# A change to a kernel

A Trainium2 kernel in raw Bass. Each change is traced through the code before it is run; then its result is given, and at the end why.

## The inputs

From the reference program:

~~~python
kernel_name = 'mk_decoder_preln_d1_seqx_r4_030a76'
~~~

The reference program's inputs, by name, type and shape:

~~~text
x: float32 [8, 256, 256]
ctx_1024: float32 [8, 77, 256]
L0_attn_Wq: float32 [256, 256]
L0_attn_Wk: float32 [256, 256]
L0_attn_Wv: float32 [256, 256]
L0_attn_Wo: float32 [256, 256]
L0_xattn_Wq: float32 [256, 256]
L0_xattn_bq: float32 [256]
L0_xattn_Wk: float32 [256, 256]
L0_xattn_bk: float32 [256]
L0_xattn_Wv: float32 [256, 256]
L0_xattn_bv: float32 [256]
L0_xattn_Wo: float32 [256, 256]
L0_xattn_bo: float32 [256]
L0_ffn_w1: float32 [1024, 256]
L0_ffn_conv_w: float32 [1024, 1, 3]
L0_ffn_conv_b: float32 [1024]
L0_ffn_w2: float32 [256, 1024]
~~~

## The kernel

This version passes the check below. Parts that the changes do not touch are left out, as marked.

~~~python
from contextlib import ExitStack
import concourse.bass as bass
from concourse import mybir
ALU = mybir.AluOpType
ACT = mybir.ActivationFunctionType
AX = mybir.AxisListType
F32 = mybir.dt.float32
BF16 = mybir.dt.bfloat16
P = 128
NB, T, D = 8, 256, 256
TT = T // P
DK = D // P
NH, HD = 16, 16
NS = 77
# ... lines 15 to 17 left out
G = 4
NG = NH // G
CH = G * TT * T
SLOTS = 6
NORM = SLOTS * HD
KD = NORM + 6
KR = 2 * SLOTS
KM = NORM + 3
# ... lines 26 to 32 stand in the diff
TINY = 1e-16
RMAX = 1e6
ROUND = 12582912.0
EUSES = 24
F_USES = 9
def layer(nc, x, ctxT, wqk, wv, wo, xwq, xbq, xwkv, xbkv, xwo, xbo, w1, cw, cb, w2, ident_d, sums_d, qk_s, norm_s, rec_s, x_s, out):
    with ExitStack() as stack:
        def sb(name, shape, dt=F32):
            return stack.enter_context(nc.sbuf_tensor(name, shape, dt))
# ... lines 42 to 49 left out
        Wqk = sb("Wqk", [P, DK, 2 * D])
        Wv = sb("Wv", [P, DK, D])
# ... lines 52 to 54 left out
        XWo = sb("XWo", [P, DK, D])
        bqk = sb("bqk", [P, 2, DK])
        bv = sb("bv", [NS, D])
        bo = sb("bo", [P, D])
        W1 = sb("W1", [P, DK, FH], BF16)
        W2 = sb("W2", [P, NC, D], BF16)
# ... lines 61 to 65 left out
        XL = sb("XL", [P, TT, D])
        Bxn = sb("Bxn", [P, TT, D])
        BxnT = sb("BxnT", [P, DK, T])
        QK = sb("QK", [P, 2, DK, T])
        QKS = sb("QKS", [P, 2, 3, DK, T], BF16)
        N3 = sb("N3", [NROWS, 3, T])
        Nb = sb("Nb", [NROWS, T])
        N3s = sb("N3s", [NROWS, 3, 3, T], BF16)
# ... lines 74 to 81 stand in the diff
        S = sb("S", [P, 2, CH])
        OT = sb("OT", [P, NG, T])
        Z = sb("Z", [P, TT, D])
        RZ = sb("RZ", [P, TT, NH])
        XR = sb("XR", [P, TT, D])
        X1 = sb("X1", [P, TT, D])
        Exn = sb("Exn", [P, TT, D])
        place0 = sb("place0", [P, DK * T])
        ExnT = place0[:, :].rearrange("p (k t) -> p k t", k=DK)
        EZ = place0[:, :].rearrange("p (j l d) -> p j l d", j=G, l=8)
        CT = sb("CT", [P, DK, NS])
        place1 = sb("place1", [P, NG * T])
        XF = place1[:, 0:DK * (T + NSP)].rearrange("p (k t) -> p k t", k=DK)
        MF = place1[0:NH, 3 * T - 32:4 * T - 32]
        OX = place1[:, :].rearrange("p (l c) -> p l c", l=8)
        OXT = place1[:, 0:DK * T].rearrange("p (k t) -> p k t", k=DK)
        QXT = sb("QXT", [P, NH, T], BF16)
        EX = sb("EX", [NS, 2, G, T])
        FXn = sb("FXn", [P, TT, D])
# ... lines 101 to 124 left out
        pR = [ps("pR0"), ps("pR1")]
        pO, pB = ps("pO"), ps("pB")
# ... lines 127 to 131 left out
        x_loaded = sem("x_loaded")
        b_full, b_read, b_sq = sem("b_full"), sem("b_read"), sem("b_sq")
        b_h, b_sub, b_m, b_l = sem("b_h"), sem("b_sub"), sem("b_m"), sem("b_l")
        b_split, n_op, n_split, b_packs, v_put = sem("b_split"), sem("n_op"), sem("n_split"), sem("b_packs"), sem("v_put")
# ... lines 136 to 141 left out
        e_full, e_read = [sem("e_full0"), sem("e_full1")], [sem("e_read0"), sem("e_read1")]
        ct_loaded, e_x1b, e_h, e_sub, e_m, e_l = (sem(s) for s in ("ct_loaded", "e_x1b", "e_h", "e_sub", "e_m", "e_l"))
# ... lines 144 to 152 left out
        def due(count):
            return not isinstance(count, int) or count > 0
        def settle(eng):
            eng.sem_inc(passed, 1)
        N_CONST = 16 * 13
        PER = EUSES // 2
        U_T, U_Q, U_KV, U_MAX, U_NM, U_ST, U_PV, U_T1, U_T2, U_Y = 0, 1, 2, 3, 9, (10, 11, 12, 13, 15, 16, 17, 18), (14, 19), 20, 22, 23
        F_X, F_S, F_H, F_MT, F_Z, F_O = 0, 1, 2, 6, 7, 8
        def in_turn(count, n):
            return min(n + count, NB) if isinstance(n, int) else n + count
        def fills(n, u):
            return PER * n + u // 2 + 1
        def sp_constants(sp):
            for dst, src in ((ident[:, :], ident_d), (sums[:, :, :, :], sums_d),
                             (Wqk[:, :, :], wqk.rearrange("(k p) o -> p k o", p=P)),
# ... lines 168 to 179 left out
        def sp_load_x(sp, n):
            if due(2 * n):
                sp.wait_ge(ln_xn["B"], 2 * n)
                settle(sp)
            if due(B_USES * n):
# ... lines 185 to 191 stand in the diff
                sp.wait_ge(b_m, 2 * n + s + 1)
# ... lines 193 to 205 stand in the diff
                sp.wait_ge(a_D, NH * n)
                settle(sp)
            for s, (pack, slots) in enumerate(((QT, Q_SLOTS), (KT, K_SLOTS))):
                for i, part in enumerate(slots):
                    sp.dma_start(pack[i * HD:(i + 1) * HD, :, :], qk_s[s, part].rearrange("(h d) t -> d h t", d=HD)).then_inc(b_packs, 16)
            sp.wait_ge(n_split, 16 * (n + 1))
            settle(sp)
            for s, pack in enumerate((QT, KT)):
                sp.dma_start(pack[NORM + 3 * s:NORM + 3 * s + 3, :, :], norm_s[:, 32 * s:32 * s + NH, :]).then_inc(b_packs, 16)
# ... lines 215 to 223 stand in the diff
            if due(n):
                sp.wait_ge(a_x1, n)
                settle(sp)
            sp.dma_start(XR[:, :, :], x_v[n]).then_inc(x1_loaded, 16)
        def sp_load_ctx(sp, n):
            if due(PER * (n - 1) + U_KV // 2 + 1):
                sp.wait_ge(e_full[0], PER * (n - 1) + U_KV // 2 + 1)
                settle(sp)
            sp.dma_start(CT[:, :, :], ctxT[n].rearrange("(k p) s -> p k s", p=P)).then_inc(ct_loaded, 16)
        def sp_x_packs(sp, n):
            sp.wait_ge(e_h, n + 1)
            settle(sp)
            sp.wait_ge(e_m, n + 1)
            settle(sp)
            sp.wait_ge(e_l, n + 1)
            settle(sp)
            sp.dma_start(x_s.rearrange("i (k p) t -> p (i k) t", p=P), XS[:, :, :, :].rearrange("p i k t -> p (i k) t")).then_inc(e_split, 16)
            sp.wait_ge(e_split, 16 * (n + 1))
            settle(sp)
# ... lines 243 to 253 left out
        def sp_keep_x2(sp, n):
            sp.wait_ge(e_read[U_Y % 2], x2_made(n))
            settle(sp)
            if due(16 * n):
                sp.wait_ge(f_stored, 16 * n)
                settle(sp)
            sp.dma_start(X2F[:, :, :], X2[:, :, :]).then_inc(x2_kept, 16)
# ... lines 261 to 266 left out
        def dve_moments(v, s, n, ready, value):
            src, (st, mv, _, _) = ln_io[s][0], ln_sb[s]
            v.wait_ge(ready, value)
            for tt in range(TT):
                v.bn_stats(st[:, tt, :], src[:, tt, :]).then_inc(ln_st[s], 1)
            v.wait_ge(ln_st[s], 2 * (n + 1))
            settle(v)
            for tt in range(TT):
                v.bn_aggr(mv[:, tt, :], st[:, tt, :]).then_inc(ln_mo[s], 1)
        def pool_rstd(g, s, n):
            _, mv, ve, rs = ln_sb[s]
            g.wait_ge(ln_mo[s], 2 * (n + 1))
            settle(g)
            g.tensor_scalar(ve[:, :], mv[:, :, 1], EPS, None, ALU.add).then_inc(ln_ve[s], 1)
            g.wait_ge(ln_ve[s], n + 1)
            g.tensor_tensor(rs[:, :], ve[:, :], halves[:, :], ALU.pow).then_inc(ln_rs[s], 1)
        def dve_normalise(v, s, n):
            (src, dst), (_, mv, _, rs) = ln_io[s], ln_sb[s]
            v.wait_ge(ln_rs[s], n + 1)
            if s == "B":
                if due(B_USES * n):
                    v.wait_ge(b_full, B_USES * n)
            for tt in range(TT):
                v.tensor_scalar(dst[:, tt, :], src[:, tt, :], mv[:, tt, 0:1], rs[:, tt:tt + 1],
                                ALU.subtract, ALU.mult).then_inc(ln_xn[s], 1)
# ... lines 292 to 296 left out
        def pe_b_xT(pe, n):
            pe.wait_ge(ln_xn["B"], 2 * (n + 1))
            if due(B_USES * n):
                pe.wait_ge(b_read, B_USES * n)
            if due(N_OPS * n):
                pe.wait_ge(n_op, N_OPS * n)
# ... lines 303 to 318 stand in the diff
            for tt in range(TT):
                for k in range(DK):
                    last = pe.matmul(pB[:, tt * D:(tt + 1) * D], BxnT[:, k, tt * P:(tt + 1) * P], Wv[:, k, :], start=(k == 0), stop=(k == DK - 1))
            last.then_inc(b_full, 1)
        def pe_b_sums(pe, n):
            pe.wait_ge(b_read, B_USES * n + 4)
            for s, sq in enumerate((XL, Bxn)):
                for k in range(DK):
                    last = pe.matmul(pB[32 * s:32 * (s + 1), 0:T], sums[:, k, s, :], sq[:, k, :], start=(k == 0), stop=(k == DK - 1))
            last.then_inc(b_full, 1)
# ... lines 329 to 343 stand in the diff
                a.wait_ge(v_put, n)
            a.activation(Vn[:, :, :, :].rearrange("p t h d -> p (t h d)"), pB[:, :], ACT.Copy).then_inc(b_read, 1)
        def qk_rest(s):
            return QK[:, s].rearrange("p k t -> p (k t)")
        def qk_part(s, i):
            return QKS[:, s, i].rearrange("p k t -> p (k t)")
        def dve_split_h(v, n):
            for s in range(2):
                v.wait_ge(b_read, B_USES * n + 2 + s)
                if s == 0:
                    if due(32 * n):
                        v.wait_ge(b_split, 32 * n)
                v.tensor_copy(qk_part(s, 0), qk_rest(s)).then_inc(b_h, 1)
        def pool_split_rest(g, n):
            for s in range(2):
                g.wait_ge(b_h, 2 * n + 1 + s)
                g.tensor_tensor(qk_rest(s), qk_rest(s), qk_part(s, 0), ALU.subtract).then_inc(b_sub, 1)
# ... lines 361 to 364 left out
        def pool_split_l(g, n):
            for s in range(2):
                g.wait_ge(b_m, 2 * n + 1 + s)
                g.tensor_tensor(qk_part(s, 2), qk_rest(s), qk_part(s, 1), ALU.subtract).then_inc(b_l, 1)
        def dve_norm_terms(v, n):
            base = N_OPS * n
            v.wait_ge(b_full, B_USES * (n + 1))
            if due(base):
                v.wait_ge(n_op, base)
            v.tensor_copy(N3[:, 0, :], pB[0:NROWS, 0:T]).then_inc(n_op, 1)
            v.tensor_scalar(Nb[:, :], pB[0:NROWS, 0:T], -1.0, 1.0, ALU.mult, ALU.add).then_inc(b_read, 1)
            v.wait_ge(b_read, B_USES * (n + 1))
            v.tensor_scalar(N3[:, 1, :], Nb[:, :], TINY, None, ALU.max).then_inc(n_op, 1)
            v.tensor_scalar(N3[:, 2, :], Nb[:, :], -TINY, None, ALU.min).then_inc(n_op, 1)
            v.wait_ge(n_op, base + 3)
            v.reciprocal(N3[:, 1:3, :], N3[:, 1:3, :]).then_inc(n_op, 1)
            v.wait_ge(n_op, base + 4)
            for i, sign in ((1, ALU.is_ge), (2, ALU.is_lt)):
                v.scalar_tensor_tensor(out=N3[32:NROWS, i, :], in0=Nb[32:NROWS, :], scalar=0.0, in1=N3[32:NROWS, i, :],
                                       op0=sign, op1=ALU.mult).then_inc(n_op, 1)
            v.wait_ge(n_op, base + 6)
# ... lines 386 to 389 left out
            v.tensor_copy(part[0], full).then_inc(n_op, 1)
            v.wait_ge(n_op, base + 7)
            v.tensor_tensor(full, full, part[0], ALU.subtract).then_inc(n_op, 1)
            v.wait_ge(n_op, base + 8)
            v.tensor_copy(part[1], full).then_inc(n_op, 1)
            v.wait_ge(n_op, base + 9)
            v.tensor_tensor(part[2], full, part[1], ALU.subtract).then_inc(n_op, 1)
        def pe_scores(pe, n, h):
            if h == 0:
# ... lines 399 to 407 stand in the diff
            for kt in range(TT):
                last = pe.matmul(pD[h % 2][:, kt * T:(kt + 1) * T], KT[0:KD, h, kt * P:(kt + 1) * P], QT[0:KD, h, :], start=True, stop=True)
            last.then_inc(a_D, 1)
        def dve_u(v, n, h):
            v.wait_ge(a_R, NH * n + h + 1)
            if due(NH * n + h - 1):
                v.wait_ge(a_u, NH * n + h - 1)
            v.tensor_scalar(RM[:, h % 2, :], pR[h % 2][:, :], RMAX, None, ALU.min).then_inc(a_rm, 1)
            v.wait_ge(a_D, NH * n + h + 1)
            if h % G == 0:
                if due(NG * (n - 1) + h // G + 1):
                    v.wait_ge(a_pv, NG * (n - 1) + h // G + 1)
# ... lines 420 to 430 stand in the diff
            g.wait_ge(a_r, NG * n + c + 1)
            g.tensor_tensor(U[:, c, :], S[:, c % 2, :], U[:, c, :], ALU.add).then_inc(a_sum, 1)
        def act_weights(a, n, c):
            a.wait_ge(a_sum, NG * n + c + 1)
            a.activation(U[:, c, :], U[:, c, :], ACT.Ln).then_inc(a_ln, 1)
            a.wait_ge(a_ln, NG * n + c + 1)
            a.activation(U[:, c, :], U[:, c, :], ACT.Exp, scale=-2.0).then_inc(a_w, 1)
        def pool_put_v(g, n):
            g.wait_ge(b_read, B_USES * n + 4)
            if due(NG * n):
                g.wait_ge(a_pv, NG * n)
            settle(g)
# ... lines 443 to 445 left out
        def pe_pv(pe, n, c):
            pe.wait_ge(a_w, NG * n + c + 1)
# ... lines 448 to 451 left out
            if c >= 2:
                if due(NG * n + c - 1):
                    pe.wait_ge(a_ot, NG * n + c - 1)
# ... lines 455 to 460 left out
        def act_ot(a, n, c):
            a.wait_ge(a_pv, NG * n + c + 1)
# ... lines 463 to 465 left out
            a.activation(OT[:, c, :], pO[:, (c % 2) * T:(c % 2 + 1) * T], ACT.Copy).then_inc(a_ot, 1)
        def pe_back(pe, n, tt):
            pe.wait_ge(a_ot, NG * (n + 1))
            if due(2 * n + tt):
                pe.wait_ge(a_z, 2 * n + tt)
            for g in range(NG):
                last = pe.transpose(pO[:, g * P:(g + 1) * P], OT[:, g, tt * P:(tt + 1) * P], ident[:, :])
            last.then_inc(a_t1, 1)
        def dve_normed(v, n, tt):
            v.wait_ge(a_t1, 2 * n + tt + 1)
            o = pO[:, :].rearrange("p (h c) -> p h c", c=32)
            v.reciprocal(RZ[:, tt, :], o[:, :, HD]).then_inc(a_rec, 1)
            v.wait_ge(a_rec, 2 * n + tt + 1)
            v.tensor_tensor(Z[:, tt, :].rearrange("p (h d) -> p h d", d=HD), o[:, :, 0:HD],
                            RZ[:, tt, :].unsqueeze(2).broadcast_to([P, NH, HD]), ALU.mult).then_inc(a_z, 1)
        def pe_forth(pe, n):
            pe.wait_ge(a_z, 2 * (n + 1))
            pe_transpose_x(pe, pO, Z).then_inc(a_t2, 1)
        def act_zT(a, n):
            a.wait_ge(a_t2, n + 1)
            a.activation(OT[:, 0:DK, :].rearrange("p k t -> p (k t)"), pO[:, :], ACT.Copy).then_inc(a_zT, 1)
        def pe_y(pe, n):
            pe.wait_ge(a_zT, n + 1)
            for tt in range(TT):
                for k in range(DK):
                    last = pe.matmul(pO[:, tt * D:(tt + 1) * D], OT[:, k, tt * P:(tt + 1) * P], Wo[:, k, :], start=(k == 0), stop=(k == DK - 1))
            last.then_inc(a_y, 1)
        def dve_x1(v, n):
            v.wait_ge(x1_loaded, 16 * (n + 1))
            v.wait_ge(a_y, n + 1)
            if due(x2_made(n - 1)):
                v.wait_ge(e_read[U_Y % 2], x2_made(n - 1))
            v.tensor_tensor(X1[:, :, :].rearrange("p t d -> p (t d)"), pO[:, :], XR[:, :, :].rearrange("p t d -> p (t d)"), ALU.add).then_inc(a_x1, 1)
        MGROUPS = ((0, 6), (6, 12), (12, 16))
        def pe_e_xT(pe, n):
            pe.wait_ge(ln_xn["E"], 2 * (n + 1))
            if due(fills(n, U_T) - 1):
                pe.wait_ge(e_read[U_T % 2], fills(n, U_T) - 1)
            pe_transpose_x(pe, pE[0], Exn).then_inc(e_full[0], 1)
        def pe_e_proj(pe, n):
            pe.wait_ge(e_read[0], PER * n + 1)
            if due(fills(n, U_Q) - 1):
                pe.wait_ge(e_read[U_Q % 2], fills(n, U_Q) - 1)
# ... lines 509 to 513 left out
            if due(fills(n, U_KV) - 1):
                pe.wait_ge(e_read[U_KV % 2], fills(n, U_KV) - 1)
# ... lines 516 to 521 left out
        def act_e_xT(a, n):
            a.wait_ge(e_full[U_T % 2], fills(n, U_T))
            bank = pE[U_T % 2]
            a.activation(ExnT[:, :, :].rearrange("p k t -> p (k t)"), bank[:, :], ACT.Copy).then_inc(e_read[0], 1)
        def pool_x1b(g, n):
            g.wait_ge(ln_xn["E"], 2 * (n + 1))
# ... lines 528 to 530 left out
        def act_e_bias(a, n):
            a.wait_ge(e_full[U_Q % 2], fills(n, U_Q))
            bank = pE[U_Q % 2]
            for k in range(DK):
                a.activation(XF[:, k, 0:T], bank[:, k * T:(k + 1) * T], ACT.Identity, bias=bqk[:, 0, k:k + 1]).then_inc((e_bias, e_read[U_Q % 2])[k], 1)
        def dve_e_bias(v, n):
# ... lines 537 to 542 left out
            v.tensor_tensor(VX[:, :, 0:HD], bank[0:NS, D:2 * D].rearrange("p (h d) -> p h d", d=HD),
                            bv[:, :].rearrange("p (h d) -> p h d", d=HD), ALU.add).then_inc(e_vx, 1)
            v.tensor_tensor(XF[:, :, T:T + NS], bank[:, 0:DK * NSP].rearrange("p (k s) -> p k s", k=DK)[:, :, 0:NS],
                            bqk[:, 1, :].unsqueeze(2).broadcast_to([P, DK, NS]), ALU.add).then_inc(e_read[U_KV % 2], 1)
        XFn = XF[:, :, 0:T + NS]
        def xs(i):
            return XS[:, i, :, 0:T + NS]
        def dve_e_split(v, n):
            v.wait_ge(e_bias, n + 1)
            v.wait_ge(e_read[U_Q % 2], fills(n, U_Q))
            v.wait_ge(e_read[U_KV % 2], fills(n, U_KV))
# ... lines 554 to 568 stand in the diff
                tt, (h0, h1) = i // 3, MGROUPS[i % 3]
                u = U_MAX + i
                if due(fills(n, u) - 1):
                    pe.wait_ge(e_read[u % 2], fills(n, u) - 1)
# ... lines 573 to 575 left out
        def dve_e_max(v, n):
            if due(fills(n - 1, U_NM)):
                v.wait_ge(e_full[U_NM % 2], fills(n - 1, U_NM))
            for i in range(6):
# ... lines 580 to 582 left out
                v.tensor_reduce(NM[:, tt, h0:h1], bank[:, 0:(h1 - h0) * NS].rearrange("p (h s) -> p h s", s=NS),
                                AX.X, ALU.max, negate=True).then_inc(e_read[(U_MAX + i) % 2], 1)
        def pe_e_maxT(pe, n):
            pe.wait_ge(e_read[(U_MAX + 4) % 2], fills(n, U_MAX + 4))
            pe.wait_ge(e_read[(U_MAX + 5) % 2], fills(n, U_MAX + 5))
# ... lines 588 to 590 left out
        def dve_e_max_split(v, n):
# ... lines 592 to 597 left out
            v.tensor_copy(MF, bank[0:NH, 0:T]).then_inc(e_read[U_NM % 2], 1)
            v.wait_ge(e_read[U_NM % 2], fills(n, U_NM))
            v.tensor_copy(MS[:, 0, :], MF).then_inc(e_mp, 1)
            v.wait_ge(e_mp, 4 * n + 1)
            v.tensor_tensor(MF, MF, MS[:, 0, :], ALU.subtract).then_inc(e_mp, 1)
# ... lines 603 to 605 left out
            v.tensor_tensor(MS[:, 2, :], MF, MS[:, 1, :], ALU.subtract).then_inc(e_mp, 1)
        def pe_e_scores(pe, n, p):
# ... lines 608 to 610 left out
            if due(fills(n, u) - 1):
                pe.wait_ge(e_read[u % 2], fills(n, u) - 1)
# ... lines 613 to 644 left out
        def pe_e_back(pe, n, i):
            u = U_T1 + i
            if due(fills(n, u) - 1):
                pe.wait_ge(e_read[u % 2], fills(n, u) - 1)
            if i == 0:
                if due(PER * n + U_PV[1] // 2 + 1):
                    pe.wait_ge(e_read[U_PV[1] % 2], PER * n + U_PV[1] // 2 + 1)
            for l in range(4):
                last = pe.transpose(pE[u % 2][:, l * P:(l + 1) * P], OX[:, 4 * i + l, :], ident[:, :])
            last.then_inc(e_full[u % 2], 1)
        def dve_e_normed(v, n, i):
# ... lines 656 to 664 left out
            last.then_inc(e_read[u % 2], 1)
        def pe_e_forth(pe, n):
            u = U_T2
            if due(fills(n, u) - 1):
                pe.wait_ge(e_read[u % 2], fills(n, u) - 1)
            pe.wait_ge(e_read[U_T1 % 2], fills(n, U_T1))
            pe.wait_ge(e_read[(U_T1 + 1) % 2], fills(n, U_T1 + 1))
            for j in range(G):
                last = pe.transpose(pE[u % 2][:, j * P:(j + 1) * P], EZ[:, j].rearrange("p l d -> p (l d)"), ident[:, :])
            last.then_inc(e_full[u % 2], 1)
        def act_e_zT(a, n):
            u = U_T2
            a.wait_ge(e_full[u % 2], fills(n, u))
            for k in range(DK):
                dst = OXT[:, k, :].rearrange("p (g j a) -> p j g a", g=NG, j=G)
                src = pE[u % 2][:, :].rearrange("p (j b g a) -> p b j g a", j=G, b=DK, g=NG)[:, k]
                last = a.activation(dst, src, ACT.Copy)
            last.then_inc(e_read[u % 2], 1)
        def pe_e_y(pe, n):
            if due(fills(n, U_Y) - 1):
                pe.wait_ge(e_read[U_Y % 2], fills(n, U_Y) - 1)
            pe.wait_ge(e_read[U_T2 % 2], fills(n, U_T2))
            for tt in range(TT):
                for k in range(DK):
                    last = pe.matmul(pE[U_Y % 2][:, tt * D:(tt + 1) * D], OXT[:, k, tt * P:(tt + 1) * P], XWo[:, k, :], start=(k == 0), stop=(k == DK - 1))
            last.then_inc(e_full[U_Y % 2], 1)
        def dve_x2(v, n):
            v.wait_ge(e_full[U_Y % 2], fills(n, U_Y))
            bank = pE[U_Y % 2]
            v.wait_ge(e_x1b, n + 1)
            if due(16 * n):
                v.wait_ge(x2_kept, 16 * n)
            if due(2 * n):
                v.wait_ge(ln_xn["F"], 2 * n)
            v.tensor_tensor(X2[:, :, :].rearrange("p t d -> p (t d)"), bank[:, :], X1[:, :, :].rearrange("p t d -> p (t d)"), ALU.add).then_inc(e_read[U_Y % 2], 1)
# ... lines 700 to 707 left out
        def dve_f_quant(v, n):
            v.wait_ge(ln_xn["F"], 2 * (n + 1))
            v.tensor_reduce(am[:, 0, :], FXn[:, :, :], AX.X, ALU.max, apply_absolute_value=True).then_inc(f_am, 1)
            v.wait_ge(f_am, n + 1)
            dve_scale(v, n, 0)
            v.wait_ge(f_q, 8 * n + 4)
            for tt in range(TT):
                v.tensor_scalar(DG[:, tt, :], ident[:, :], iv[:, 0, tt:tt + 1], None, ALU.mult).then_inc(f_dg, 1)
            for tt in range(TT):
                v.tensor_scalar(FXn[:, tt, :], FXn[:, tt, :], sc[:, 0, tt:tt + 1], ROUND, ALU.mult, ALU.add).then_inc(f_t, 1)
        def pe_f_xT(pe, n):
# ... lines 719 to 725 stand in the diff
            a.wait_ge(f_full, F_USES * n + F_X + 1)
            a.activation(XQT[:, :, :].rearrange("p k t -> p (k t)"), pB[:, :], ACT.Identity, bias=minus_round[:, :]).then_inc(f_read, 1)
        def pe_f_spread(pe, n, u, dg):
# ... lines 729 to 731 left out
            pe.matmul(pB[:, 0:T], ones[:, :], DG[:, :, :], start=True, stop=True).then_inc(f_full, 1)
        def act_f_row(a, n, u, row):
            a.wait_ge(f_full, F_USES * n + u + 1)
            a.activation(row[:, :], pB[:, 0:T], ACT.Copy).then_inc(f_read, 1)
        def pe_f_h(pe, n, i):
# ... lines 737 to 741 left out
            for c in range(2 * i, 2 * i + 2):
                for k in range(DK):
                    last = pe.matmul(pB[:, (c % 2) * T:(c % 2 + 1) * T], W1[:, k, c * P:(c + 1) * P], XQT[:, k, :], start=(k == 0), stop=(k == DK - 1))
            last.then_inc(f_full, 1)
        def dve_f_h(v, n, i):
            v.wait_ge(f_read, F_USES * n + F_S + 1)
            v.wait_ge(f_full, F_USES * n + F_H + i + 1)
            if i == 0:
                v.memset(HC[:, :, 0:T + 2:T + 1], 0.0).then_inc(f_edge, 1)
            v.tensor_tensor(HC[:, 2 * i:2 * i + 2, 1:T + 1], pB[:, :].rearrange("p (c t) -> p c t", c=2),
                            srow[:, :].unsqueeze(1).broadcast_to([P, 2, T]), ALU.mult).then_inc(f_read, 1)
        def act_f_conv(a, n, i):
            a.wait_ge(f_read, F_USES * n + F_H + i + 1)
            for c in range(2 * i, 2 * i + 2):
                a.activation(Y[:, c, :], HC[:, c, 1:T + 1], ACT.Identity, bias=CB[:, c:c + 1], scale=CW[:, c, 1:2]).then_inc(f_c0, 1)
# ... lines 757 to 780 left out
        def dve_f_quant2(v, n):
            v.wait_ge(f_full, F_USES * n + F_MT + 1)
            v.tensor_reduce(am[:, 1, :], pB[:, 0:T].rearrange("p (t c) -> p t c", t=TT), AX.X, ALU.max).then_inc(f_read, 1)
# ... lines 784 to 793 left out
        def dve_f_zq(v, n):
            v.wait_ge(f_z, n + 1)
            v.tensor_scalar(ZQ[:, :, :].rearrange("p c t -> p (c t)"), Y[:, :, :].rearrange("p c t -> p (c t)"), ROUND, ROUND, ALU.add, ALU.subtract).then_inc(f_zq, 1)
        def pe_f_out(pe, n):
# ... lines 798 to 800 left out
            for tt in range(TT):
                for c in range(NC):
                    last = pe.matmul(pB[:, tt * D:(tt + 1) * D], ZQ[:, c, tt * P:(tt + 1) * P], W2[:, c, :], start=(c == 0), stop=(c == NC - 1))
            last.then_inc(f_full, 1)
        def dve_f_out(v, n):
            v.wait_ge(x2_kept, 16 * (n + 1))
            v.wait_ge(f_full, F_USES * n + F_O + 1)
            for tt in range(TT):
                v.scalar_tensor_tensor(out=X2F[:, tt, :], in0=pB[:, tt * D:(tt + 1) * D], scalar=iv[:, 1, tt:tt + 1],
                                       in1=X2F[:, tt, :], op0=ALU.mult, op1=ALU.add).then_inc((f_out, f_read)[tt], 1)
        def live(n):
            return not isinstance(n, int) or 0 <= n < NB
        block = stack.enter_context(nc.Block())
        @block.sync
        def _(sp):
            sp_constants(sp)
# ... lines 817 to 844 stand in the diff
        def _(g):
            g.memset(ones[:, :], 1.0).then_inc(c_set, 1)
            g.memset(halves[:, :], -0.5).then_inc(c_set, 1)
# ... lines 848 to 851 left out
                g.wait_ge(c_set, 4 + count)
                g.memset(block, value).then_inc(c_set, 1)
            g.wait_ge(c_set, 9)
# ... lines 855 to 876 stand in the diff
                    pool_sum(g, nA, 2)
                if live(nE):
                    pool_x1b(g, nE)
                if live(nA):
                    pool_sum(g, nA, 3)
                if live(nF):
# ... lines 883 to 893 stand in the diff
            a.wait_ge(consts, N_CONST)
# ... lines 895 to 924 stand in the diff
                for c in range(NG):
                    if live(nA):
# ... lines 927 to 929 left out
                    if live(nE):
                        for p in range(2 * c, 2 * c + 2):
                            act_e_exp(a, nE, p)
                        if c % 2 == 1:
# ... lines 934 to 948 stand in the diff
            v.wait_ge(wstage, 32)
            for i in range(2):
                v.tensor_reduce(wsum[:, i:i + 1], U[:, i, :], AX.X, ALU.add, apply_absolute_value=True).then_inc(w_abs, 1)
            v.wait_ge(w_tot, 1)
            v.tensor_scalar(wmean[:, :], pB[:, 0:2], 1.0 / (D * FH), 1e-5, ALU.mult, ALU.max).then_inc(w_mean, 1)
# ... lines 954 to 956 left out
            for i, w in ((0, W1[:, :, :].rearrange("p k o -> p (k o)")), (1, W2[:, :, :].rearrange("p k o -> p (k o)"))):
                v.tensor_scalar(S[:, i, :], U[:, i, :], wrec[:, i:i + 1], ROUND, ALU.mult, ALU.add).then_inc(w_q, 1)
                v.wait_ge(w_q, 3 * i + 1)
                v.tensor_scalar(S[:, i, :], S[:, i, :], ROUND, -1.0, ALU.subtract, ALU.max).then_inc(w_q, 1)
# ... lines 961 to 963 left out
            wk = Wqk[:, :, D:2 * D]
            v.tensor_scalar(wk, wk, -2.0, None, ALU.mult).then_inc(wk_scaled, 1)
            v.wait_ge(w_q, 6)
# ... lines 967 to 1000 stand in the diff
                        dve_f_h(v, nF, i)
                        dve_f_conv(v, nF, i - 1)
# ... lines 1003 to 1005 left out
                for c in range(NG):
                    if live(nB):
                        for h in range(G * c, G * c + G):
                            dve_u(v, nB, h)
                    if c == 1 and live(nF):
# ... lines 1011 to 1031 stand in the diff
            pe.wait_ge(c_set, 9)
            pe.wait_ge(w_abs, 2)
            pe.matmul(pB[:, 0:2], ones[:, :], wsum[:, :], start=True, stop=True).then_inc(w_tot, 1)
            pe.wait_ge(wk_scaled, 1)
            pe.wait_ge(w_mean, 1)
# ... lines 1037 to 1061 stand in the diff
                for c in range(NG):
                    if live(nA):
                        pe_pv(pe, nA, c)
                    for i in range(2):
                        if live(nE):
                            pe_e_scores(pe, nE, 2 * c + i)
                        if live(nB):
                            for h in range(G * c + 2 * i, G * c + 2 * i + 2):
                                pe_scores(pe, nB, h)
                    if c % 2 == 1 and live(nE):
# ... lines 1072 to 1096 stand in the diff
    import numpy as _np
    import concourse.bacc as _bacc
    from concourse import mybir as _mybir
# ... lines 1100 to 1135 left out
~~~

## The check

Each version is built for the chip and then run in the instruction-level simulator with its race detector on. The run must end, and the outputs must be finite and agree with the reference within bounds. A version can fail by a data race, a semaphore race, a deadlock, NaN or inf, wrong values, a read of memory that it has not written, or a refusal by the build. The simulator fills memory that was never written with NaN and refuses most reads of bytes that still belong to an earlier tile.

## Change 1, to the kernel above

~~~diff
--- before.py
+++ after.py
@@ -26,7 +26,8 @@
 Q_SLOTS = (0, 0, 0, 1, 1, 2)
 K_SLOTS = (0, 1, 2, 0, 1, 0)
 NROWS = 64
-B_PACKS = 2 * SLOTS + 2 + 2 * G
+RG = 2
+B_PACKS = 2 * SLOTS + 2 + 2 * RG
 N_OPS = 10
 B_USES = 5
 EPS = 1e-5
@@ -74,8 +75,8 @@
         Vn = sb("Vn", [P, TT, NH, HD])
         QT = sb("QT", [P, NH, T], BF16)
         KT = sb("KT", [P, NH, T], BF16)
-        QR = sb("QR", [P, NG, T], BF16)
-        KRt = sb("KRt", [P, NG, T], BF16)
+        QR = sb("QR", [32 * RG, NH // RG, T], BF16)
+        KRt = sb("KRt", [32 * RG, NH // RG, T], BF16)
         V = sb("V", [P, TT, NH, 32])
         RM = sb("RM", [P, 2, 512])
         U = sb("U", [P, NG, CH])
@@ -185,7 +186,7 @@
                 sp.wait_ge(b_full, B_USES * n)
                 settle(sp)
             sp.dma_start(XL[:, :, :], x_v[n]).then_inc(x_loaded, 16)
-        def sp_packs(sp, n):
+        def sp_qk_parts(sp, n):
             for s in range(2):
                 sp.wait_ge(b_h, 2 * n + s + 1)
                 settle(sp)
@@ -193,13 +194,18 @@
                 settle(sp)
                 sp.wait_ge(b_l, 2 * n + s + 1)
                 settle(sp)
+                if s == 0 and due(16 * B_PACKS * n):
+                    sp.wait_ge(b_packs, 16 * B_PACKS * n)
+                    settle(sp)
                 sp.dma_start(qk_s[s].rearrange("i (k p) t -> p (i k) t", p=P), QKS[:, s].rearrange("p i k t -> p (i k) t")).then_inc(b_split, 16)
+        def sp_norm_parts(sp, n):
             sp.wait_ge(n_op, N_OPS * (n + 1))
             settle(sp)
             sp.dma_start(norm_s.rearrange("i r t -> r i t"), N3s[:, :, 0, :]).then_inc(n_split, 16)
             for s, slots in enumerate((Q_SLOTS, K_SLOTS)):
                 for i, part in enumerate(slots):
                     sp.dma_start(rec_s[s, i].rearrange("v h t -> h v t"), N3s[32 * s:32 * s + NH, part, 1:3, :]).then_inc(rec_split, 16)
+        def sp_packs(sp, n):
             sp.wait_ge(b_split, 32 * (n + 1))
             settle(sp)
             if due(NH * n):
@@ -215,9 +221,9 @@
             sp.wait_ge(rec_split, 16 * 2 * SLOTS * (n + 1))
             settle(sp)
             for s, rec in enumerate((QR, KRt)):
-                for j in range(G):
+                for j in range(RG):
                     sp.dma_start(rec[32 * j:32 * j + KR, :, :],
-                                 rec_s[s].rearrange("i v (g j) t -> j (i v) g t", j=G)[j]).then_inc(b_packs, 16)
+                                 rec_s[s].rearrange("i v (g j) t -> j (i v) g t", j=RG)[j]).then_inc(b_packs, 16)
         def x2_made(n):
             return PER * n + U_Y // 2 + 1
         def sp_load_x1(sp, n):
@@ -303,16 +309,15 @@
             if due(F_USES * (n - 3)):
                 pe.wait_ge(f_read, F_USES * (n - 3))
             pe_transpose_x(pe, pB, Bxn).then_inc(b_full, 1)
-        def pe_b_qk(pe, n):
-            for s in range(2):
-                pe.wait_ge(b_read, B_USES * n + 1 + s)
-                if due(2 * n + s):
-                    pe.wait_ge(b_sq, 2 * n + s)
-                for o in range(DK):
-                    for k in range(DK):
-                        c = s * D + o * P
-                        last = pe.matmul(pB[:, o * T:(o + 1) * T], Wqk[:, k, c:c + P], BxnT[:, k, :], start=(k == 0), stop=(k == DK - 1))
-                last.then_inc(b_full, 1)
+        def pe_b_qk(pe, n, s):
+            pe.wait_ge(b_read, B_USES * n + 1 + s)
+            if due(2 * n + s):
+                pe.wait_ge(b_sq, 2 * n + s)
+            for o in range(DK):
+                for k in range(DK):
+                    c = s * D + o * P
+                    last = pe.matmul(pB[:, o * T:(o + 1) * T], Wqk[:, k, c:c + P], BxnT[:, k, :], start=(k == 0), stop=(k == DK - 1))
+            last.then_inc(b_full, 1)
         def pe_b_v(pe, n):
             pe.wait_ge(b_read, B_USES * n + 3)
             pe.wait_ge(b_sq, 2 * n + 2)
@@ -329,15 +334,13 @@
         def act_b_xT(a, n):
             a.wait_ge(b_full, B_USES * n + 1)
             a.activation(BxnT[:, :, :].rearrange("p k t -> p (k t)"), pB[:, :], ACT.Copy).then_inc(b_read, 1)
-        def act_b_qk(a, n):
-            for s in range(2):
-                a.wait_ge(b_full, B_USES * n + 2 + s)
-                if s == 0:
-                    if due(2 * n):
-                        a.wait_ge(b_l, 2 * n)
-                a.activation(QK[:, s].rearrange("p k t -> p (k t)"), pB[:, :], ACT.Copy).then_inc(b_read, 1)
-                sq = (XL, Bxn)[s]
-                a.activation(sq[:, :, :].rearrange("p t d -> p (t d)"), pB[:, :], ACT.Square).then_inc(b_sq, 1)
+        def act_b_qk(a, n, s):
+            a.wait_ge(b_full, B_USES * n + 2 + s)
+            if s == 0 and due(2 * n):
+                a.wait_ge(b_l, 2 * n)
+            a.activation(QK[:, s].rearrange("p k t -> p (k t)"), pB[:, :], ACT.Copy).then_inc(b_read, 1)
+            sq = (XL, Bxn)[s]
+            a.activation(sq[:, :, :].rearrange("p t d -> p (t d)"), pB[:, :], ACT.Square).then_inc(b_sq, 1)
         def act_b_v(a, n):
             a.wait_ge(b_full, B_USES * n + 4)
             if due(n):
@@ -399,9 +402,9 @@
                 pe.wait_ge(b_packs, 16 * B_PACKS * (n + 1))
             if due(NH * n + h - 1):
                 pe.wait_ge(a_rm, NH * n + h - 1)
-            r0 = 32 * (h % G)
+            r0, rb = 32 * (h % RG), h // RG
             for kt in range(TT):
-                last = pe.matmul(pR[h % 2][:, kt * T:(kt + 1) * T], KRt[r0:r0 + KR, h // G, kt * P:(kt + 1) * P], QR[r0:r0 + KR, h // G, :], start=True, stop=True)
+                last = pe.matmul(pR[h % 2][:, kt * T:(kt + 1) * T], KRt[r0:r0 + KR, rb, kt * P:(kt + 1) * P], QR[r0:r0 + KR, rb, :], start=True, stop=True)
             last.then_inc(a_R, 1)
             if due(NH * n + h - 1):
                 pe.wait_ge(a_u, NH * n + h - 1)
@@ -420,11 +423,12 @@
             v.wait_ge(a_rm, NH * n + h + 1)
             v.scalar_tensor_tensor(out=U[:, h // G, (h % G) * 512:(h % G + 1) * 512], in0=pD[h % 2][:, :], scalar=0.0,
                                    in1=RM[:, h % 2, :], op0=ALU.max, op1=ALU.mult).then_inc(a_u, 1)
-        def act_roots(a, n, c):
+        def act_root(a, n, c):
             a.wait_ge(a_u, NH * n + G * (c + 1))
             if due(NG * n + c - 1):
                 a.wait_ge(a_sum, NG * n + c - 1)
             a.activation(S[:, c % 2, :], U[:, c, :], ACT.Sqrt).then_inc(a_s, 1)
+        def act_root1(a, n, c):
             a.wait_ge(a_s, NG * n + c + 1)
             a.activation(U[:, c, :], U[:, c, :], ACT.Sqrt, bias=1.0).then_inc(a_r, 1)
         def pool_sum(g, n, c):
@@ -554,15 +558,12 @@
             if due(16 * n):
                 v.wait_ge(e_split, 16 * n)
             v.tensor_copy(xs(0), XFn).then_inc(e_h, 1)
-        def pool_e_rest(g, n):
-            g.wait_ge(e_h, n + 1)
-            g.tensor_tensor(XFn, XFn, xs(0), ALU.subtract).then_inc(e_sub, 1)
-        def dve_e_m(v, n):
+            v.wait_ge(e_h, n + 1)
+            v.tensor_tensor(XFn, XFn, xs(0), ALU.subtract).then_inc(e_sub, 1)
             v.wait_ge(e_sub, n + 1)
             v.tensor_copy(xs(1), XFn).then_inc(e_m, 1)
-        def pool_e_l(g, n):
-            g.wait_ge(e_m, n + 1)
-            g.tensor_tensor(xs(2), XFn, xs(1), ALU.subtract).then_inc(e_l, 1)
+            v.wait_ge(e_m, n + 1)
+            v.tensor_tensor(xs(2), XFn, xs(1), ALU.subtract).then_inc(e_l, 1)
         def pe_e_max(pe, n):
             pe.wait_ge(e_packs, 16 * 2 * SLOTS * (n + 1))
             for i in range(6):
@@ -719,7 +720,7 @@
             if due(F_USES * n + F_X):
                 pe.wait_ge(f_read, F_USES * n + F_X)
             pe.wait_ge(b_read, B_USES * in_turn(4, n))
-            pe.wait_ge(n_op, N_OPS * in_turn(4, n))
+            pe.wait_ge(n_op, N_OPS * (in_turn(4, n) - 1) + 1)
             pe.wait_ge(f_t, 2 * (n + 1))
             pe_transpose_x(pe, pB, FXn).then_inc(f_full, 1)
         def act_f_xT(a, n):
@@ -817,28 +818,34 @@
             sp.wait_ge(c_set, 9)
             def body(b):
                 nB, nA, nE, nF = b + 1, b, b - 1, b - 2
-                if live(nB):
-                    sp_load_x(sp, nB)
+                tA, tE = b - 1, b - 2
+                if live(tE):
+                    sp_keep_x2(sp, tE)
+                if live(tA) and live(tA + 1):
+                    sp_load_x1(sp, tA + 1)
+                if live(nB):
+                    sp_qk_parts(sp, nB)
                 if live(nE):
                     sp_x_packs(sp, nE)
                 if live(nB):
-                    sp_packs(sp, nB)
+                    sp_norm_parts(sp, nB)
                 if live(nE):
                     sp_max(sp, nE)
-                if live(nE + 1):
+                if live(nB):
+                    sp_packs(sp, nB)
+                if live(nB + 1):
+                    sp_load_x(sp, nB + 1)
+                if live(nE) and live(nE + 1):
                     sp_load_ctx(sp, nE + 1)
                 if live(nF):
                     sp_store(sp, nF)
-                if live(nE):
-                    sp_keep_x2(sp, nE)
-                if live(nA) and live(nA + 1):
-                    sp_load_x1(sp, nA + 1)
-            sp_load_x1(sp, 0)
-            for b in range(-1, 3):
-                body(b)
-            with sp.Fori(3, NB - 1) as b:
-                body(b)
-            for b in range(NB - 1, NB + 2):
+            sp_load_x(sp, 0)
+            sp_load_ctx(sp, 0)
+            for b in range(-1, 4):
+                body(b)
+            with sp.Fori(4, NB - 2) as b:
+                body(b)
+            for b in range(NB - 2, NB + 2):
                 body(b)
             sp.wait_ge(f_stored, 16 * NB)
         @block.gpsimd
@@ -855,22 +862,19 @@
             g.wait_ge(consts, N_CONST)
             def body(b):
                 nB, nA, nE, nF = b + 1, b, b - 1, b - 2
-                if live(nE):
-                    pool_rstd(g, "E", nE)
+                tA, tE = b - 1, b - 2
                 if live(nB):
                     pool_rstd(g, "B", nB)
-                if live(nF):
-                    pool_rstd(g, "F", nF)
                 if live(nA):
                     pool_sum(g, nA, 0)
                 if live(nE):
-                    pool_e_rest(g, nE)
+                    pool_rstd(g, "E", nE)
+                if live(nF):
+                    pool_rstd(g, "F", nF)
                 if live(nB):
                     pool_split_rest(g, nB)
                 if live(nA):
                     pool_sum(g, nA, 1)
-                if live(nE):
-                    pool_e_l(g, nE)
                 if live(nB):
                     pool_split_l(g, nB)
                 if live(nA):
@@ -883,11 +887,11 @@
                     pool_f_z(g, nF)
                 if live(nB):
                     pool_put_v(g, nB)
-            for b in range(-1, 3):
-                body(b)
-            with g.Fori(3, NB - 1) as b:
-                body(b)
-            for b in range(NB - 1, NB + 2):
+            for b in range(-1, 4):
+                body(b)
+            with g.Fori(4, NB - 2) as b:
+                body(b)
+            for b in range(NB - 2, NB + 2):
                 body(b)
         @block.scalar
         def _(a):
@@ -895,30 +899,46 @@
             a.wait_ge(c_set, 9)
             def body(b):
                 nB, nA, nE, nF = b + 1, b, b - 1, b - 2
+                tA, tE = b - 1, b - 2
+                if live(nB):
+                    act_b_xT(a, nB)
                 a.preload_act_table(ACT.Sqrt)
                 if live(nA):
-                    act_roots(a, nA, 0)
-                if live(nB):
-                    act_b_xT(a, nB)
+                    act_root(a, nA, 0)
+                if live(tE):
+                    act_e_zT(a, tE)
+                if live(tA):
+                    act_zT(a, tA)
+                if live(nB):
+                    act_b_qk(a, nB, 0)
+                if live(nA):
+                    act_root1(a, nA, 0)
+                if live(nB):
+                    act_b_qk(a, nB, 1)
+                if live(nA):
+                    act_root(a, nA, 1)
+                if live(nB):
+                    act_b_v(a, nB)
                 if live(nE):
                     act_e_xT(a, nE)
                 if live(nA):
-                    act_roots(a, nA, 1)
-                if live(nB):
-                    act_b_qk(a, nB)
+                    act_root1(a, nA, 1)
                 if live(nE):
                     act_e_bias(a, nE)
-                if live(nB):
-                    act_b_v(a, nB)
-                if live(nA):
-                    act_roots(a, nA, 2)
                 if live(nF):
                     act_f_xT(a, nF)
                     act_f_row(a, nF, F_S, srow)
                 if live(nA):
-                    act_roots(a, nA, 3)
+                    act_root(a, nA, 2)
+                    act_root1(a, nA, 2)
                 if live(nF):
-                    for i in range(4):
+                    for i in range(2):
+                        act_f_conv(a, nF, i)
+                if live(nA):
+                    act_root(a, nA, 3)
+                    act_root1(a, nA, 3)
+                if live(nF):
+                    for i in range(2, 4):
                         act_f_conv(a, nF, i)
                     act_f_silu(a, nF)
                 a.preload_act_table_set("natural_log_exp_and_others")
@@ -934,15 +954,11 @@
                             act_e_ox(a, nE, c // 2)
                     if live(nA):
                         act_ot(a, nA, c)
-                if live(nE):
-                    act_e_zT(a, nE)
-                if live(nA):
-                    act_zT(a, nA)
-            for b in range(-1, 3):
-                body(b)
-            with a.Fori(3, NB - 1) as b:
-                body(b)
-            for b in range(NB - 1, NB + 2):
+            for b in range(-1, 4):
+                body(b)
+            with a.Fori(4, NB - 2) as b:
+                body(b)
+            for b in range(NB - 2, NB + 2):
                 body(b)
         @block.vector
         def _(v):
@@ -967,34 +983,43 @@
             v.wait_ge(c_set, 9)
             def body(b):
                 nB, nA, nE, nF = b + 1, b, b - 1, b - 2
+                tA, tE = b - 1, b - 2
+                if live(nB):
+                    dve_moments(v, "B", nB, x_loaded, 16 * (nB + 1))
+                if live(tE):
+                    for i in range(2):
+                        dve_e_normed(v, tE, i)
+                if live(nB):
+                    dve_normalise(v, "B", nB)
+                if live(tA):
+                    for tt in range(TT):
+                        dve_normed(v, tA, tt)
+                if live(tE):
+                    dve_x2(v, tE)
+                if live(tA):
+                    dve_x1(v, tA)
                 if live(nE):
                     dve_moments(v, "E", nE, a_x1, nE + 1)
-                if live(nB):
-                    dve_moments(v, "B", nB, x_loaded, 16 * (nB + 1))
+                if live(nF):
+                    dve_moments(v, "F", nF, e_read[U_Y % 2], x2_made(nF))
                 if live(nE):
                     dve_normalise(v, "E", nE)
                 if live(nB):
-                    dve_normalise(v, "B", nB)
+                    dve_split_h(v, nB)
                 if live(nF):
-                    dve_moments(v, "F", nF, e_read[U_Y % 2], x2_made(nF))
                     dve_normalise(v, "F", nF)
+                    dve_f_quant(v, nF)
                 if live(nE):
                     dve_e_bias(v, nE)
                     dve_e_split(v, nE)
                 if live(nB):
-                    dve_split_h(v, nB)
-                if live(nF):
-                    dve_f_quant(v, nF)
-                if live(nE):
-                    dve_e_m(v, nE)
-                if live(nB):
                     dve_split_m(v, nB)
                     dve_norm_terms(v, nB)
+                if live(nF):
+                    for i in range(1):
+                        dve_f_h(v, nF, i)
                 if live(nE):
                     dve_e_max(v, nE)
-                if live(nF):
-                    dve_f_h(v, nF, 0)
-                if live(nE):
                     dve_e_max_split(v, nE)
                 if live(nF):
                     for i in range(1, 4):
@@ -1011,21 +1036,11 @@
                         dve_f_zq(v, nF)
                     if c == 2 and live(nF):
                         dve_f_out(v, nF)
-                if live(nE):
-                    for i in range(2):
-                        dve_e_normed(v, nE, i)
-                if live(nA):
-                    for tt in range(TT):
-                        dve_normed(v, nA, tt)
-                if live(nE):
-                    dve_x2(v, nE)
-                if live(nA):
-                    dve_x1(v, nA)
-            for b in range(-1, 3):
-                body(b)
-            with v.Fori(3, NB - 1) as b:
-                body(b)
-            for b in range(NB - 1, NB + 2):
+            for b in range(-1, 4):
+                body(b)
+            with v.Fori(4, NB - 2) as b:
+                body(b)
+            for b in range(NB - 2, NB + 2):
                 body(b)
         @block.tensor
         def _(pe):
@@ -1037,25 +1052,42 @@
             pe.wait_ge(w_q, 6)
             def body(b):
                 nB, nA, nE, nF = b + 1, b, b - 1, b - 2
+                tA, tE = b - 1, b - 2
+                if live(tE):
+                    for i in range(2):
+                        pe_e_back(pe, tE, i)
+                if live(tA):
+                    pe_back(pe, tA, 0)
                 if live(nB):
                     pe_b_xT(pe, nB)
+                if live(tA):
+                    pe_back(pe, tA, 1)
+                if live(tE):
+                    pe_e_forth(pe, tE)
+                if live(tA):
+                    pe_forth(pe, tA)
+                if live(nB):
+                    pe_b_qk(pe, nB, 0)
+                if live(tE):
+                    pe_e_y(pe, tE)
+                if live(tA):
+                    pe_y(pe, tA)
+                if live(nB):
+                    pe_b_qk(pe, nB, 1)
+                    pe_b_v(pe, nB)
+                    pe_b_sums(pe, nB)
                 if live(nE):
                     pe_e_xT(pe, nE)
-                if live(nB):
-                    pe_b_qk(pe, nB)
-                if live(nE):
                     pe_e_proj(pe, nE)
-                if live(nB):
-                    pe_b_v(pe, nB)
-                    pe_b_sums(pe, nB)
                 if live(nF):
                     pe_f_xT(pe, nF)
                     pe_f_spread(pe, nF, F_S, 2)
+                    pe_f_h(pe, nF, 0)
                 if live(nE):
                     pe_e_max(pe, nE)
                     pe_e_maxT(pe, nE)
                 if live(nF):
-                    for i in range(4):
+                    for i in range(1, 4):
                         pe_f_h(pe, nF, i)
                     pe_f_hmaxT(pe, nF)
                     pe_f_spread(pe, nF, F_Z, 4)
@@ -1072,25 +1104,11 @@
                         pe_e_pv(pe, nE, c // 2)
                     if c == 2 and live(nF):
                         pe_f_out(pe, nF)
-                if live(nE):
-                    for i in range(2):
-                        pe_e_back(pe, nE, i)
-                if live(nA):
-                    for tt in range(TT):
-                        pe_back(pe, nA, tt)
-                if live(nE):
-                    pe_e_forth(pe, nE)
-                if live(nA):
-                    pe_forth(pe, nA)
-                if live(nE):
-                    pe_e_y(pe, nE)
-                if live(nA):
-                    pe_y(pe, nA)
-            for b in range(-1, 3):
-                body(b)
-            with pe.Fori(3, NB - 1) as b:
-                body(b)
-            for b in range(NB - 1, NB + 2):
+            for b in range(-1, 4):
+                body(b)
+            with pe.Fori(4, NB - 2) as b:
+                body(b)
+            for b in range(NB - 2, NB + 2):
                 body(b)
 _OUT = (8, 256, 256)
 def kernel(**inputs):
~~~

### Trace

1. The diff in its own order.
 - Constants: `RG = 2`; `B_PACKS` becomes 12 + 2 + 4 = 18.
 - `QR`, `KRt` go from [128, 4, T] to [64, 8, T] BF16.
 - `sp_packs` is split into `sp_qk_parts`, `sp_norm_parts` and `sp_packs`, with a new wait on `b_packs`; the reciprocal packs loop over `RG`.
 - `pe_b_qk` and `act_b_qk` take `s` as an argument.
 - `pe_scores` uses `r0 = 32 * (h % RG)` and `rb = h // RG`.
 - `act_roots` is cut into `act_root` and `act_root1`.
 - The E split (`e_h`, `e_sub`, `e_m`, `e_l`) moves wholly onto VectorE.
 - `pe_f_xT` waits for a smaller `n_op`.
 - SP body: reordered; `sp_keep_x2` takes `tE = b - 2` and `sp_load_x1` takes `tA + 1`; the prologue before the loop changes.
 - GpSimd, ScalarE, VectorE and TensorE bodies: the tails of stages A and E move to the head of the next body, under `tA` and `tE`; peeled trips become -1..3, loop 4..5, then 6..9.

2. Pack counts. `b_packs` gets 12 increments of 16 from the Q/K slots, 2 from the norms, and 2 × RG = 4 from the reciprocals, 18 in all. `pe_scores` waits 16 * `B_PACKS` * (n + 1), which is 288 for n = 0. The count agrees with the constant.

3. Pack shapes. `rec_s[s].rearrange("i v (g j) t -> j (i v) g t", j=RG)[j]` gives [12, 8, T], because 16 heads over j = 2 leave g = 8. The destination `rec[32 * j:32 * j + KR, :, :]` is 12 partitions × 8 × T. Head h = g * 2 + j sits at row 32 * (h % 2), block h // 2; h = 5 reads rows 32..43, block 2, as written. Start rows 0 and 32 are legal tile positions. Each buffer grows from 2048 to 4096 bytes per partition, 4 KiB together; the full space total cannot be formed from the printed lines.

4. Do the two row tiles share a PSUM bank? Output is `pR[h % 2]`, and with RG = 2 the row tile is also h % 2, so each row tile has its own bank. This closes.

5. Does `sp_qk_parts` overwrite `qk_s` under the pack reads of the previous n? `if s == 0 and due(16 * B_PACKS * n): sp.wait_ge(b_packs, ...)` comes first; for n = 1 it needs 288, the full landing of n = 0. The later write of `norm_s` and `rec_s` is on the same SP queue behind that wait. Closed.

6. E split on VectorE: `v.tensor_copy(xs(0), XFn)` raises `e_h`, `v.wait_ge(e_h, n + 1)` precedes the subtract, `e_sub` precedes the copy to `xs(1)`, and `e_m` precedes the last subtract. Every same-engine read-after-write has its semaphore, which the Trainium skill (VectorE: DVE Perf Modes) asks for. SP still waits on `e_h`, `e_m` and `e_l`. Closed.

7. `pe_f_xT`: the first `n_op` increment of a round is the copy `N3[:, 0, :]` from `pB`; the other read of `pB` raises `b_read`, waited as B_USES * in_turn(4, n). Both reads of the bank are covered by these two waits. Closed.

8. `x` loads. Prologue `sp_load_x(sp, 0)`, then `sp_load_x(sp, nB + 1)` at b = -1 loads 1, at b = 0 loads 2, at b = 5 loads 7, and b = 6 fails `live(8)`. All eight are loaded. The target `XL` is protected by `b_full` ≥ 5n, which includes the sums matmul that reads `XL`.

9. `ctx` loads. Prologue `sp_load_ctx(sp, 0)`: PER * (-1) + 2 = -10 is not due. Then `live(nE) and live(nE + 1)` loads 1 at b = 1, and 7 at b = 7. All eight are loaded.

10. `x1` loads, the same count. The removed line `sp_load_x1(sp, 0)` loaded index 0; the old body loaded nA + 1 from nA = 0. The new prologue has only `sp_load_x(sp, 0)` and `sp_load_ctx(sp, 0)`. The new body has `if live(tA) and live(tA + 1): sp_load_x1(sp, tA + 1)` with `tA = b - 1`. At b = -1, tA = -2, nothing. At b = 0, tA = -1, and `live(-1)` is false, so index 0 is skipped although tA + 1 = 0. At b = 1, tA = 0, index 1 is asked for. Is index 0 loaded anywhere else?

11. `x1_loaded` is incremented in the printed code only by `sp_load_x1`. The left-out part of `sp_constants` stands unchanged and coexisted with the explicit load of index 0, with DMA counts on `consts`; nothing printed gives another increment. So `x1_loaded` stays 0 up to b = 1.

12. At b = 1 SP enters `sp_load_x1(sp, 1)`: `due(1)` holds, so `sp.wait_ge(a_x1, 1)`. `a_x1` is raised only by `dve_x1`. VectorE at b = 1 reaches `dve_x1(v, 0)`: `v.wait_ge(x1_loaded, 16 * (0 + 1))`, with the semaphore at 0. SP waits for VectorE and VectorE waits for SP, at the head of that body, on any schedule.

13. Could VectorE fail to need it? `tA = 0` is live at b = 1, and its earlier waits can be met: `x_loaded` 48 from the load of index 2 at b = 0, before SP blocks. The rest follows: `dve_moments(v, "E", 0, a_x1, 1)` is behind it, so GpSimd, ScalarE and TensorE drain and stop as well.

14. Could a race come first? The trips b = -1 and 0 run only stages B and A; `QK`, `QKS` and `pB` there keep their `b_read`, `b_sq`, `b_l` and `b_split` waits. For `U`, `act_root1` waits on `a_s` and `pool_sum` on `a_r`. No unordered pair shows before b = 1.

15. Weighing: the packing change, the E split and the loop bounds hold. The missing load of `XR` for index 0 is certain and circular with `a_x1`. The forecast is a hang: SP at `a_x1` ≥ 1, VectorE at `x1_loaded` ≥ 16.

Verdict before the run: it deadlocks (chance of passing: 3 in 100).

### Result

The version deadlocked.

~~~text
DeadlockException: Deadlock detected!
simulate(): machine quiescent with 33 timeline(s) still parked — deadlock:
  core 0 I-1319: parked on SemWait { wait: SyncWait { sync_type: semaphore, id: 146, ant_name: Some("e_full0"), wait_mode: sem_ge_imm, wait_value: Some(1), wait_reg: None }, receive_overhead_ns: 8 }
  core 0 I-191: parked on SemWait { wait: SyncWait { sync_type: semaphore, id: 140, ant_name: Some("a_x1"), wait_mode: sem_ge_imm, wait_value: Some(1), wait_reg: None }, receive_overhead_ns: 0 }
  core 0 I-2419: parked on SemWait { wait: SyncWait { sync_type: semaphore, id: 141, ant_name: Some("x1_loaded"), wait_mode: sem_ge_imm, wait_value: Some(16), wait_reg: None }, receive_overhead_ns: 11 }
  core 0 I-4856: parked on SemWait { wait: SyncWait { sync_type: semaphore, id: 190, ant_name: Some("E_xn"), wait_mode: sem_ge_imm, wait_value: Some(2), wait_reg: None }, receive_overhead_ns: 29 }
[cut]
~~~

## Trying a fix

Steps 10 to 12 found it. I-191 is SP's wait in `sp_load_x1(sp, 1)` for `a_x1` ≥ 1; I-2419 is the wait in `dve_x1(v, 0)` for `x1_loaded` ≥ 16. Index 0 needs its load back, before the first `body`, where `due(0)` adds no wait.

~~~diff
--- before.py
+++ after.py
@@ -842,4 +842,5 @@
             sp_load_x(sp, 0)
             sp_load_ctx(sp, 0)
+            sp_load_x1(sp, 0)
             for b in range(-1, 4):
                 body(b)
~~~

The load raises `x1_loaded` to 16, so `dve_x1(v, 0)` can raise `a_x1` and release SP; the body then supplies indices 1 to 7, eight loads in all. No buffer or semaphore is added. The risk is a second fault in the moved tails of A and E from b = 1 on, which the hang hid. Their printed waits and engine orders look consistent, but some are left out. Chance of passing: 82 in 100.

The patched version passed the check.

The pass confirms that the prologue load ends the hang, and that with it the moved tails meet no further fault in the simulator; the patched version was not run on a chip. It cures the fault and gives up no overlap and no part of the change. Guarding the body's call with `live(tA + 1)` alone would also load index 0, at b = 0; no run tested that.

## Why change 1 failed

The rule comes from the code: each load of `XR` must raise the semaphore that its consumer waits for once per batch, index 0 included. Before the change the prologue's `sp_load_x1(sp, 0)` supplied the first load ahead of the loop, and each later one waited only for an earlier batch.

A chip would hang too: the two engines' waits are circular on every schedule, and the Trainium skill (Debugging Trainium Hangs) names unsatisfiable semaphore waits as a cause.

The trace in hindsight. The forecast of a hang was right, and steps 10 to 12 decided it; the message confirms both semaphores and both values. Recounted: 18 packs and 288; 2048 to 4096 bytes per pack buffer; -10 for the first ctx wait; `x_loaded` 48 after three loads. One line of step 1 is false for GpSimd: that body moves no tail and never uses its new `tA, tE`; it only reorders calls and drops the two of the E split. Nothing in the forecast rests on it. Step 11 rested partly on the left-out lines of `sp_constants`, and the parked wait for 16 settles that nothing there brings the semaphore to 16. Step 3 left the space total open; the program was built and ran. The pass of the patched version, which keeps the new packs, the E split and the loop bounds, shows that these run without a fault in the simulator only.

To carry over. When a pipelined loop's tail moves into the next trip and a load is rewritten as "next index", list which call loads index 0 and check that this load can be issued and can raise its semaphore without waiting, directly or through another engine, for its own consumer. The consumer may begin its wait before the load lands.
